# A change to a kernel

A Trainium2 kernel in raw Bass. Each change is traced through the code before it is run; then its result is given, and at the end why.

## The inputs

The reference program's inputs, by name, type and shape:

~~~text
L0_attn_y_all: float32 [8, 2048, 256]
L0_attn_Wq: float32 [256, 256]
L0_attn_bq: float32 [256]
L0_attn_Wk: float32 [256, 256]
L0_attn_bk: float32 [256]
L0_attn_Wv: float32 [256, 256]
L0_attn_bv: float32 [256]
L0_attn_Wo: float32 [256, 256]
L0_attn_bo: float32 [256]
L0_ffn_w_gate: float32 [704, 256]
L0_ffn_w_up: float32 [704, 256]
L0_ffn_w_down: float32 [256, 704]
~~~

## The kernel

This version passes the check below. Parts that the changes do not touch are left out, as marked.

~~~python
import concourse.bass as bass
from concourse import mybir
from contextlib import ExitStack
F32 = mybir.dt.float32
F32R = mybir.dt.float32r
BF16 = mybir.dt.bfloat16
U32 = mybir.dt.uint32
ALU = mybir.AluOpType
ACT = mybir.ActivationFunctionType
AX = mybir.AxisListType
P = 128
BATCH, SEQ, H, INNER = 8, 2048, 256, 704
KH = H // P
TILES = SEQ // P
CHUNK = 4
ROWS = CHUNK * P
CHUNKS = TILES // CHUNK
# ... lines 18 to 21 left out
LAG = 5
# ... lines 23 to 29 left out
FFN_TILES = 2 * INNER // P
def groups(i):
    return i // CHUNK + 1
# ... lines 33 to 41 left out
def program(nc, y, Wq, bq, Wk, bk, Wv, bv, Wo, bo, wg, wu, wd, out):
    ctx = ExitStack()
    with ctx:
        def sb(name, shape, dt=F32):
            return ctx.enter_context(nc.sbuf_tensor(name, shape, dt))
        def sem(name):
            return ctx.enter_context(nc.semaphore(name))
# ... lines 49 to 55 left out
        vbias = sb("vbias", [P, H])
# ... lines 57 to 59 left out
        y_in = sb("y_in", [P, 2 * CHUNK, H])
# ... lines 61 to 63 left out
        v_hi, v_lo = sb("v_hi", [P, TILES, H], F32R), sb("v_lo", [P, TILES, H], F32R)
        pT_hi, pT_lo = sb("pT_hi", [P, 2, ROWS], F32R), sb("pT_lo", [P, 2, ROWS], F32R)
        probs = sb("probs", [P, 2, SEQ])
        yb = sb("yb", [P, 2, H])
# ... lines 68 to 75 left out
        z2, x2 = sb("z2", [P, H]), sb("x2", [P, 2, H])
        chunk_max = sb("chunk_max", [P, CHUNKS])
        table_probe = sb("table_probe", [P, 1])
        row_shift = sb("row_shift", [P, 2])
        neg_max = sb("neg_max", [P, 1])
        exp_bias = sb("exp_bias", [P, 2])
        row_sum, row_inv = sb("row_sum", [P, 2]), sb("row_inv", [P, 1])
# ... lines 83 to 87 left out
        psS = ctx.enter_context(nc.psum_tensor("psS", [P, CHUNKS * ROWS], F32))
        psA = ctx.enter_context(nc.psum_tensor("psA", [P, ROWS], F32))
        psB = ctx.enter_context(nc.psum_tensor("psB", [P, ROWS], F32))
        psC = ctx.enter_context(nc.psum_tensor("psC", [P, ROWS], F32))
        psO = ctx.enter_context(nc.psum_tensor("psO", [P, ROWS], F32))
# ... lines 93 to 100 left out
        y_loaded = [sem(f"y_loaded{n}") for n in range(2)]
        scores_done = sem("scores_done")
        turned_p = sem("turned_p")
        pv_group = sem("pv_group")
        proj_done = sem("proj_done")
        v_done = sem("v_done")
        turned_y = sem("turned_y")
# ... lines 108 to 111 left out
        down_done = sem("down_done")
        exp_done = sem("exp_done")
        pT_hi_set = sem("pT_hi_set")
        proj_hi_set = sem("proj_hi_set")
        v_hi_set = sem("v_hi_set")
# ... lines 117 to 120 left out
        max_part = sem("max_part")
        max_merged = sem("max_merged")
        max_done = sem("max_done")
        pT_lo_set = sem("pT_lo_set")
        proj_lo_set = sem("proj_lo_set")
        v_lo_set = sem("v_lo_set")
        yT_lo_set = sem("yT_lo_set")
        xT_lo_set = sem("xT_lo_set")
        hT_lo_set = sem("hT_lo_set")
        h_done = sem("h_done")
        ln1 = sem("ln1")
# ... lines 132 to 138 left out
        ln2 = sem("ln2")
        x2_done = sem("x2_done")
        yb_set = sem("yb_set")
        y_shift_set = sem("y_shift_set")
        row_shift_set = sem("row_shift_set")
        rstd1_set = sem("rstd1_set")
        rstd2_set = sem("rstd2_set")
# ... lines 146 to 149 left out
        raw = probs[:, :, :].rearrange("p a n -> p (a n)")
# ... lines 151 to 164 left out
        def setup_bank(n):
            return psS[:, (n % SETUP_BANKS) * ROWS:(n % SETUP_BANKS + 1) * ROWS]
        w_banks = []
        for k in range(KH):
            for c in range(-(-FFN_TILES // CHUNK)):
                lo, hi = c * CHUNK, min((c + 1) * CHUNK, FFN_TILES)
                w_banks.append((setup_bank(len(w_banks))[:, 0:(hi - lo) * P],
                                wgu_hi[:, k, lo * P:hi * P], wgu_lo[:, k, lo * P:hi * P]))
# ... lines 173 to 178 left out
        def score_bank(c):
            return psS[:, c * ROWS:(c + 1) * ROWS]
        value_bank, x_bank = score_bank(2), score_bank(3)
# ... lines 182 to 187 left out
        def group_width(i, g):
            return min(CHUNK, i + 1 - g * CHUNK) * P
# ... lines 190 to 193 left out
        def turns(i):
            return divmod(i, TILES)
        def after_tile(it, t, each=1, more=0):
            return it * (TILES * each) + (t * each + more)
        def after_group(it, t, g):
            on, i = turns(t)
            return it * GROUPS_BEFORE[TILES] + (on * GROUPS_BEFORE[TILES] + GROUPS_BEFORE[i] + g)
        def after_piece(it, c, more):
            return it * (KH * CHUNKS) + (KH * c + more)
# ... lines 203 to 210 stand in the diff
            return work if r == CHUNK - 1 else []
        def work_counted(it, kind, which):
            return after_pair(it, which) if kind == "pair" else after_piece(it, which[0], which[1] + 1)
        def work_split(kind):
            return yT_lo_set if kind == "pair" else proj_lo_set
        def pair_cols(pair):
            n = pair % (TILES // 2)
            return slice(n * 2 * P, (n + 1) * 2 * P)
        def after_pair(it, pair):
            return it * (TILES // 2) + pair + 1
        def y_landed(it, t):
            return it * (16 * CHUNKS // 2) + 16 * (t // CHUNK // 2 + 1)
# ... lines 223 to 226 left out
        y_v = y.rearrange("b (c j p) h -> b c p j h", c=CHUNKS, j=CHUNK)
        out_v = out.rearrange("b (i p) h -> (b i) p h", p=P)
        loads_early = 2
        @block.sync
        def _(sp):
            def load(batch, c):
                slot = (c % 2) * CHUNK
                sp.dma_start(y_in[:, slot:slot + CHUNK, :], y_v[batch, c % CHUNKS]).then_inc(y_loaded[c % 2], 16)
            load(0, 0)
            sp.dma_start(blocks(raw_q, H), Wq.rearrange("(k p) n -> p k n", p=P)).then_inc(w_loaded, 16)
            sp.dma_start(blocks(raw_k, H), Wk.rearrange("(k p) n -> p k n", p=P)).then_inc(w_loaded, 16)
            sp.dma_start(blocks(raw_v, H), Wv.rearrange("(k p) n -> p k n", p=P)).then_inc(w_loaded, 16)
            sp.dma_start(blocks(raw_o, H), Wo.rearrange("(k p) n -> p k n", p=P)).then_inc(w_loaded, 16)
            sp.dma_start(raw_bq, bq.rearrange("(k p) -> p k", p=P), allow_slow_non_contiguous=True).then_inc(w_loaded, 16)
            sp.dma_start(raw_bk, bk.rearrange("(k p) -> p k", p=P), allow_slow_non_contiguous=True).then_inc(w_loaded, 16)
            sp.dma_start(raw_bv, bv.rearrange("(k p) -> p k", p=P), allow_slow_non_contiguous=True).then_inc(w_loaded, 16)
            sp.dma_start(raw_bo, bo.rearrange("(a n) -> a n", a=1)).then_inc(w_loaded, 16)
            gu = blocks(raw_gu, H)
            full, rest = divmod(INNER, P)
            sp.dma_start(gu[:, 0:full, :], wg[0:full * P, :].rearrange("(j p) n -> p j n", p=P)).then_inc(ffn_loaded, 16)
            sp.dma_start(gu[0:rest, full, :], wg[full * P:INNER, :]).then_inc(ffn_loaded, 16)
            sp.dma_start(gu[rest:P, full, :], wu[0:P - rest, :]).then_inc(ffn_loaded, 16)
            sp.dma_start(gu[:, full + 1:FFN_TILES, :],
                         wu[P - rest:INNER, :].rearrange("(j p) n -> p j n", p=P)).then_inc(ffn_loaded, 16)
            sp.dma_start(raw_d[:, :].rearrange("p (k n) -> p k n", n=INNER),
# ... lines 252 to 259 stand in the diff
                    load(batches[on], c)
                if t >= LAG or not isinstance(it, int):
                    wait(sp, x2_done, after_tile(it, t - LAG, more=1))
# ... lines 263 to 277 stand in the diff
            pool.memset(ident_bf[:, :], 0.0).then_inc(consts_set, 1)
            pool.memset(mask[:, :], 0.0).then_inc(consts_set, 1)
            pool.memset(minus_half[:, :], -0.5).then_inc(consts_set, 1)
# ... lines 281 to 296 left out
            pool.tensor_tensor(up, up, up_magic, ALU.add).then_inc(up_quant, 1)
            pool.wait_ge(up_quant, 2)
            pool.tensor_tensor(up, up, up_magic, ALU.subtract).then_inc(up_quant, 1)
            pool.wait_ge(up_quant, 3)
            pool.tensor_tensor(blocks(up), blocks(up), spread(wscale[:, 1, :], DW // BLOCK), ALU.mult).then_inc(up_quant, 1)
            def shift_product(it, t):
                wait(pool, y_loaded[(t // CHUNK) % 2], y_landed(it, t))
                wait(pool, row_shift_set, after_tile(it, t))
                pool.tensor_tensor(y_shift[:, :], y_in[:, t % (2 * CHUNK), :], shift_w[:, :],
                                   ALU.mult).then_inc(y_shift_set, 1)
            shift_product(0, 0)
# ... lines 308 to 310 left out
            def short(t):
                return 1 <= t % TILES <= CHUNK
            def h_times_scale(it, tile):
                wait(pool, turned_h, after_tile(it, tile - 2, 2, 2))
                wait(pool, h_quant, after_tile(it, tile, 4, 3))
                pool.tensor_tensor(
                    hq[:, tile % 2, :, 0:HALF].rearrange("p a (b k) -> p a b k", k=BLOCK),
                    hp.rearrange("p (a b k) -> p a b k", a=2, k=BLOCK),
# ... lines 319 to 326 stand in the diff
                    pool.tensor_tensor(xp[:, :], xv[:, :], xp[:, :], ALU.subtract).then_inc(x_quant, 1)
                    wait(pool, x_quant, after_tile(it, t - 2, 4, 3))
# ... lines 329 to 359 stand in the diff
                    parts = h_add, first_rstd, h_subtract, x_div
                else:
                    parts = h_add, h_subtract, h_product, first_rstd, x_div
                for part in parts:
# ... lines 364 to 372 stand in the diff
                if kind == "pair":
                    wait(act, turned_y, work_counted(it, kind, which))
                    act.activation(yT_hi[:, :, pair_cols(which)], psC[:, :].rearrange("p (k n) -> p k n", k=KH),
                                   ACT.Copy).then_inc(yT_hi_set, 1)
                else:
                    wait(act, proj_done, work_counted(it, kind, which))
                    act.activation(piece_dst(which, qT_hi), psC[:, :], ACT.Identity,
                                   bias=qbias[:, which[1]:which[1] + 1]).then_inc(proj_hi_set, 1)
            def sum_shift(it, t):
                wait(act, y_shift_set, after_tile(it, t, more=1))
                act.activation(y_shift[:, :], y_shift[:, :], ACT.Identity, bias=shift_b[:, :],
                               accum_out=row_shift[:, t % 2:t % 2 + 1]).then_inc(row_shift_set, 1)
            act.wait_ge(prep, PREP_ATTN)
            for work in first_work:
                copy_work(0, *work)
            sum_shift(0, 0)
# ... lines 389 to 397 stand in the diff
                        wait(act, pv_group, after_group(it, t - 1, g - 1))
                        slot = (GROUPS_BEFORE[turns(t - 1)[1]] + g) % 2
                        w = group_width(turns(t - 1)[1], g)
                        act.activation(pT_hi[:, slot, 0:w], psAB(g)[:, 0:w], ACT.Copy).then_inc(pT_hi_set, 1)
                def copy_h(a):
                    wait(act, turned_h, after_tile(it, t - 4, 2, a + 1))
                    ps = psA if a == 0 else psB
                    act.activation(hT_hi[:, a, :], ps[:, 0:HPAD], ACT.Copy).then_inc(hT_hi_set, 1)
                def silu(a):
                    wait(act, gate_done, after_tile(it, t - 2, 2, a + 1))
                    wait(act, h_done, after_tile(it, t - 3, 2, a + 1))
                    act.activation(gate[:, a * HALF:(a + 1) * HALF], gate_bank(a)[:, 0:HALF],
# ... lines 410 to 449 stand in the diff
            def link(ins):
                count[0] += 1
                ins.then_inc(prep, 1)
                dve.wait_ge(prep, count[0])
            def split(hi, lo, src):
                link(dve.tensor_copy(hi, src))
                link(dve.tensor_tensor(lo, src, hi.bitcast(F32), ALU.subtract))
            def w_scales(w, n):
                link(dve.tensor_reduce(wamax[:, n, :], blocks(w), AX.X, ALU.max, apply_absolute_value=True))
# ... lines 459 to 467 left out
            def w_add(w, n):
                link(dve.tensor_tensor(w, w, w_magic[:, n, :], ALU.add))
            def w_subtract(w, n):
                link(dve.tensor_tensor(w, w, w_magic[:, n, :], ALU.subtract))
# ... lines 472 to 477 left out
            for k in range(KH):
                for spread_b, b in ((raw_bvb, raw_bv), (raw_bkb, raw_bk)):
                    link(dve.tensor_scalar(spread_b[:, k * P:(k + 1) * P], hq[:, 0, 0, 0:P], b[:, k:k + 1], None,
                                           ALU.add))
            dve.wait_ge(prep_pe, 1)
            link(dve.tensor_scalar(raw_qT, psS[:, 0:KH * H], QSCALE, None, ALU.mult))
            link(dve.tensor_copy(raw_kT, psS[:, ROWS:ROWS + KH * H]))
            link(dve.tensor_copy(raw_vT, psS[:, 2 * ROWS:2 * ROWS + KH * H]))
# ... lines 486 to 494 left out
            split(wqk_hi[:, :, :].rearrange("p k n -> p (k n)"), wqk_lo[:, :, :].rearrange("p k n -> p (k n)"),
                  psS[:, 0:KH * H])
            split(wvo_hi[:, :, :].rearrange("p k n -> p (k n)"), wvo_lo[:, :, :].rearrange("p k n -> p (k n)"),
                  psS[:, ROWS:ROWS + KH * H])
            link(dve.tensor_copy(vbias[:, :], psS[:, 2 * ROWS:2 * ROWS + H]))
            link(dve.tensor_copy(shift_w[:, :], psS[:, 2 * ROWS + H:3 * ROWS]))
            link(dve.tensor_copy(qbias[:, :], psS[:, 3 * ROWS:3 * ROWS + KH]))
            link(dve.tensor_scalar(shift_b[:, :], psS[:, 3 * ROWS + KH:3 * ROWS + KH + 1], 1.0 / H, None, ALU.mult))
            assert count[0] == PREP_ATTN
            def rest_of_work(it, kind, which):
                if kind == "pair":
                    wait(dve, yT_hi_set, work_counted(it, kind, which))
                    dve.tensor_tensor(yT_lo[:, :, pair_cols(which)], psC[:, :].rearrange("p (k n) -> p k n", k=KH),
                                      yT_hi[:, :, pair_cols(which)].bitcast(F32), ALU.subtract).then_inc(yT_lo_set, 1)
                else:
                    wait(dve, proj_hi_set, work_counted(it, kind, which))
                    dve.scalar_tensor_tensor(out=piece_dst(which, qT_lo), in0=psC[:, :],
                                             scalar=qbias[:, which[1]:which[1] + 1],
                                             in1=piece_dst(which, qT_hi).bitcast(F32), op0=ALU.add,
                                             op1=ALU.subtract).then_inc(proj_lo_set, 1)
# ... lines 515 to 530 left out
            w_times_scale(down, 0)
            assert count[0] == PREP_D
# ... lines 533 to 541 stand in the diff
                        slot = (GROUPS_BEFORE[turns(t - 1)[1]] + g) % 2
                        w = group_width(turns(t - 1)[1], g)
                        dve.tensor_tensor(pT_lo[:, slot, 0:w], psAB(g)[:, 0:w], pT_hi[:, slot, 0:w].bitcast(F32),
                                          ALU.subtract).then_inc(pT_lo_set, 1)
                def rest_of_h(a):
                    wait(dve, hT_hi_set, after_tile(it, t - 4, 2, a + 1))
                    ps = psA if a == 0 else psB
                    dve.tensor_tensor(hT_lo[:, a, :], ps[:, 0:HPAD], hT_hi[:, a, :].bitcast(F32),
                                      ALU.subtract).then_inc(hT_lo_set, 1)
# ... lines 551 to 556 left out
                def block_max(done, src, amax):
                    dve.tensor_reduce(amax, blocks(src), AX.X, ALU.max, apply_absolute_value=True).then_inc(done, 1)
# ... lines 559 to 571 left out
                def magics(done, exponent, tile, magic):
                    wait(dve, exponent, after_tile(it, tile, more=1))
                    dve.tensor_scalar(magic, magic, MAGIC, MAGIC, ALU.mult, ALU.max).then_inc(done, 1)
                def h_max(tile, a):
# ... lines 576 to 637 stand in the diff
                if late:
                    wait_stats2()
# ... lines 640 to 642 left out
                    variance2()
                else:
# ... lines 645 to 714 stand in the diff
                pe.matmul(dst, a_hi, b_hi, start=first, stop=False)
                pe.matmul(dst, a_hi, b_lo, start=False, stop=False)
# ... lines 717 to 719 left out
            for n, raw_w in enumerate((raw_q, raw_k, raw_v)):
                for k in range(KH):
                    for m in range(KH):
                        mm = pe.transpose(psS[:, n * ROWS + m * H + k * P:n * ROWS + m * H + (k + 1) * P],
# ... lines 724 to 726 left out
            def product(dst, a, b, extra=None):
                for k in range(KH):
                    mm = pe.matmul(dst, a(k), b(k), start=(k == 0), stop=(k == KH - 1 and extra is None))
                if extra is not None:
# ... lines 731 to 738 left out
            for m in range(KH):
                product(psS[:, m * H:(m + 1) * H], lambda k: block_of(raw_qT, k, m), lambda k: rows_of(raw_kT, k))
                product(psS[:, ROWS + m * H:ROWS + (m + 1) * H], lambda k: block_of(raw_vT, k, m),
                        lambda k: rows_of(raw_o, k))
                product(psS[:, 3 * ROWS + m:3 * ROWS + m + 1], lambda k: block_of(raw_kT, k, m),
                        lambda k: raw_bq[:, k:k + 1])
            product(psS[:, 3 * ROWS + KH:3 * ROWS + KH + 1], lambda k: spread_of(raw_bkb, k),
                    lambda k: raw_bq[:, k:k + 1])
            product(psS[:, 2 * ROWS:2 * ROWS + H], lambda k: spread_of(raw_bvb, k), lambda k: rows_of(raw_o, k),
                    (raw_ones, raw_bo))
            product(psS[:, 2 * ROWS + H:3 * ROWS], lambda k: spread_of(raw_bkb, k),
                    lambda k: rows_of(raw_qT, k)).then_inc(prep_pe, 1)
            def do_work(it, kind, which):
                if kind == "pair":
                    wait(pe, y_loaded[(which // 2) % 2], y_landed(it, 2 * which))
                    for k in range(KH):
                        for j in range(2):
                            mm = pe.transpose(psC[:, (2 * k + j) * P:(2 * k + j + 1) * P],
                                              y_in[:, which % 4 * 2 + j, k * P:(k + 1) * P], ident[:, :])
                    mm.then_inc(turned_y, 1)
                else:
                    c, m = which
                    wait(pe, yT_lo_set, after_pair(it, 2 * c + 1))
                    cols = slice(c % CHUNKS * ROWS, (c % CHUNKS + 1) * ROWS)
# ... lines 763 to 767 left out
            for n, work in enumerate(first_work):
                if n > 0:
                    wait(pe, work_split(first_work[n - 1][0]), work_counted(0, *first_work[n - 1]))
                do_work(0, *work)
# ... lines 772 to 776 left out
            for n in range(GU_BANKS):
                k, c = divmod(n, GU_BANKS // KH)
                wait_bank(n)
                for j in range(c * CHUNK, min((c + 1) * CHUNK, FFN_TILES)):
                    mm = pe.transpose(setup_bank(n)[:, (j % CHUNK) * P:(j % CHUNK + 1) * P],
# ... lines 782 to 784 left out
            for q in range(KD):
# ... lines 786 to 788 left out
                for a in range(2):
                    for m in range(KH):
                        col = m * INNER + a * HALF + q * P
# ... lines 792 to 808 stand in the diff
                        lo, hi = c * ROWS, min((c + 1) * ROWS, (i + 1) * P)
                        diagonal = c == groups(i) - 1
                        for k in range(KH):
                            mm = three(psS[:, lo:hi], qT_hi[:, par, k, q], qT_lo[:, par, k, q],
                                       yT_hi[:, k, lo:hi], yT_lo[:, k, lo:hi], k == 0, k == KH - 1 and not diagonal)
                        if diagonal:
                            mm = pe.matmul(psS[:, hi - P:hi], ident_bf[:, :], mask[:, :], start=False, stop=True)
                        mm.then_inc(scores_done, 1)
                def turn_p(g, freed):
                    if g < n:
                        if g == 0:
                            wait(pe, exp_done, after_tile(it, tp, more=1))
                        wait(pe, *freed)
                        for j in range(g * CHUNK, min((g + 1) * CHUNK, ip + 1)):
                            mm = pe.transpose(psAB(g)[:, (j % CHUNK) * P:(j % CHUNK + 1) * P],
                                              probs[:, tp % 2, j * P:(j + 1) * P], ident[:, :])
                        mm.then_inc(turned_p, 1)
                def with_v(g):
                    if 0 <= g < n:
# ... lines 828 to 834 stand in the diff
                        slot = (GROUPS_BEFORE[ip] + g) % 2
                        for j in range(g * CHUNK, min((g + 1) * CHUNK, ip + 1)):
                            cols = slice((j % CHUNK) * P, (j % CHUNK + 1) * P)
                            mm = three(psO[:, 0:H], pT_hi[:, slot, cols], pT_lo[:, slot, cols],
                                       v_hi[:, j, :], v_lo[:, j, :], j == 0, j == ip)
# ... lines 840 to 846 left out
                def half(dst, col):
                    for k in range(KH):
                        ks = slice(k * P, (k + 1) * P)
                        mm = three(dst[:, 0:HALF], xT_hi[:, ks], xT_lo[:, ks],
# ... lines 851 to 862 stand in the diff
                            wait(pe, work_split(work[m - 1][0]), work_counted(it, *work[m - 1]))
                        elif t > 0 and chunk_work(t - 1):
                            wait(pe, work_split(chunk_work(t - 1)[-1][0]), work_counted(it, *chunk_work(t - 1)[-1]))
                        do_work(it, *work[m])
# ... lines 867 to 869 left out
                turn_p(2, (pT_lo_set, after_group(it, tp, 1)))
                if n > 2:
                    with_v(1)
                next_chunk(1)
                turn_p(3, (pT_lo_set, after_group(it, tp, 2)))
# ... lines 875 to 881 stand in the diff
                    for k in range(KH):
                        cols = slice(i * P, (i + 1) * P)
# ... lines 884 to 895 stand in the diff
                        mm = pe.transpose(x_bank[:, k * P:(k + 1) * P], xq[:, k * P:(k + 1) * P], ident[:, :])
                    mm.then_inc(turned_x, 1)
# ... lines 898 to 922 stand in the diff
                        mm = three(psO[:, 0:H], hT_hi[:, a, js], hT_lo[:, a, js], wd_hi[:, j, :], wd_lo[:, j, :],
                                   j == 0, j == 2 * KD - 1)
                    mm.then_inc(down_done, 1)
# ... lines 926 to 934 stand in the diff
    import numpy as _np
    import concourse.bacc as _bacc
# ... lines 937 to 945 left out
    args.append(nc.dram_tensor("out_0", (BATCH, SEQ, H), F32, kind="ExternalOutput").ap())
# ... lines 947 to 949 left out
~~~

## The check

Each version is built for the chip and then run in the instruction-level simulator with its race detector on. The run must end, and the outputs must be finite and agree with the reference within bounds. A version can fail by a data race, a semaphore race, a deadlock, NaN or inf, wrong values, a read of memory that it has not written, or a refusal by the build. The simulator fills memory that was never written with NaN and refuses most reads of bytes that still belong to an earlier tile. The race detector takes semaphore waits and drains, with what follows from them, as order. Queue order serves between TensorE's matmuls and transposes, except in the row-tile case below; on another engine it does not order a compute instruction's write after an earlier compute instruction's read, whatever the distance. It also counts as data races, when nothing orders them, two engines on one PSUM bank and 32-partition quadrant, reads included; two matmuls from different row tiles of one tiling mode into one bank and quadrant; and two Pool instructions in which different Q7 cores both read or both write the same 16 partitions, the cores being counted from each operand's start partition. A wait on an engine's compute instruction covers its earlier compute instructions. Most reads of SBUF or PSUM bytes last written under another tensor's name are refused, padding included.

## Change 1, to the kernel above

~~~diff
--- before.py
+++ after.py
@@ -203,8 +203,12 @@
         def wait(eng, semaphore, value):
             if not (isinstance(value, int) and value <= 0):
                 eng.wait_ge(semaphore, value)
-        def chunk_work(t):
+        def exists(tile, end):
+            return tile >= 0 and (end is None or tile < end)
+        def chunk_work(t, end=None):
             c, r = t // CHUNK + 1, t % CHUNK
+            if not exists(c * CHUNK, end):
+                return []
             work = [("pair", 2 * c), ("pair", 2 * c + 1), ("piece", (c, 0)), ("piece", (c, 1))]
             if c % CHUNKS:
                 return [work[r]]
@@ -252,8 +256,8 @@
                          wd.rearrange("(k p) n -> p k n", p=P)).then_inc(ffn_loaded, 16)
             for c in range(1, loads_early):
                 load(0, c)
-            def step(it, t, batches):
-                if t % CHUNK == CHUNK - 1:
+            def step(it, t, batches, end=None):
+                if t % CHUNK == CHUNK - 1 and (end is None or (t // CHUNK + loads_early) * CHUNK < end):
                     wait(sp, yb_set, after_tile(it, t, more=1))
                     c = t // CHUNK + loads_early
                     on = c // CHUNKS
@@ -263,15 +267,15 @@
                     sp.dma_start(out_v[after_tile(it, t - LAG)], x2[:, (t - LAG) % 2, :]).then_inc(stored[(t - LAG) % 2], 16)
             for t in range(LAG):
                 step(0, t, {0: 0})
-            with sp.Fori(1, BATCH + 1) as nth:
-                batches = {-1: nth - 1, 0: sp.snap(nth % BATCH)}
+            with sp.Fori(1, BATCH) as nth:
                 for t in range(LAG - TILES, LAG):
-                    step(nth, t, batches)
+                    step(nth, t, {-1: nth - 1, 0: nth})
+            for t in range(LAG, LAG + TILES):
+                step(BATCH - 1, t, {0: BATCH - 1}, end=TILES)
             for n in range(2):
                 sp.wait_ge(stored[n], 16 * (BATCH * TILES // 2 + 1))
-            total_loads = loads_early + (BATCH * TILES + LAG) // CHUNK
             for n in range(2):
-                sp.wait_ge(y_loaded[n], 16 * ((total_loads + 1 - n) // 2))
+                sp.wait_ge(y_loaded[n], 16 * (BATCH * CHUNKS // 2))
         @block.gpsimd
         def _(pool):
             pool.memset(ident[:, :], 0.0).then_inc(consts_set, 1)
@@ -319,8 +323,10 @@
                     hscale[:, tile % 2, :].rearrange("p (a b) -> p a b", a=2).unsqueeze(3)
                     .broadcast_to([P, 2, HALF // BLOCK, BLOCK]),
                     ALU.mult).then_inc(h_quant, 1)
-            def step(it, t):
-                if t >= 2:
+            def step(it, t, end=None):
+                def has(lag):
+                    return exists(t - lag, end)
+                if has(2):
                     wait(pool, x_magic, after_tile(it, t - 2, more=1))
                     pool.tensor_tensor(xv[:, :], xv[:, :], xp[:, :], ALU.add).then_inc(x_quant, 1)
                     wait(pool, x_quant, after_tile(it, t - 2, 4, 2))
@@ -329,31 +335,32 @@
                     wait(pool, turned_x, after_tile(it, t - 3, more=1))
                     pool.tensor_tensor(blocks(xq[:, :]), blocks(xp[:, :]), spread(xscale[:, t % 2, :], H // BLOCK),
                                        ALU.mult).then_inc(x_quant, 1)
-                if t >= 4 and short(t - 1):
+                if has(4) and short(t - 1):
                     h_times_scale(it, t - 4)
-                if t >= 3:
+                if has(3):
                     quant_div(h_quant, it, t - 3, hv, h, hinv[:, :], INNER // BLOCK, h_scale, 5)
-                shift_product(it, t + 1)
-                if t >= 5:
+                if has(-1):
+                    shift_product(it, t + 1)
+                if has(5):
                     wait(pool, ln2, after_tile(it, t - 5, 4, 4))
                     pool.tensor_tensor(rstd2[:, :], ve2[:, :], minus_half[:, :], ALU.pow).then_inc(rstd2_set, 1)
                 def h_add():
-                    if t >= 3:
+                    if has(3):
                         wait(pool, h_magic, after_tile(it, t - 3, more=1))
                         pool.tensor_tensor(hv, hv, hp, ALU.add).then_inc(h_quant, 1)
                 def h_subtract():
-                    if t >= 3:
+                    if has(3):
                         wait(pool, h_quant, after_tile(it, t - 3, 4, 2))
                         pool.tensor_tensor(hp, hv, hp, ALU.subtract).then_inc(h_quant, 1)
                 def h_product():
-                    if t >= 3:
+                    if has(3):
                         h_times_scale(it, t - 3)
                 def first_rstd():
-                    if t >= 1:
+                    if has(1):
                         wait(pool, ln1, after_tile(it, t - 1, 5, 5))
                         pool.tensor_tensor(rstd1[:, :], ve1[:, :], minus_half[:, :], ALU.pow).then_inc(rstd1_set, 1)
                 def x_div():
-                    if t >= 1:
+                    if has(1):
                         quant_div(x_quant, it, t - 1, xv[:, :], x1[:, (t - 1) % 4, :], xinv[:, :], H // BLOCK,
                                   x_scale, 4)
                 if short(t):
@@ -364,9 +371,11 @@
                     part()
             for t in range(LAG):
                 step(0, t)
-            with pool.Fori(0, BATCH) as it:
+            with pool.Fori(0, BATCH - 1) as it:
                 for t in range(LAG, LAG + TILES):
                     step(it, t)
+            for t in range(LAG, LAG + TILES):
+                step(BATCH - 1, t, end=TILES)
         @block.scalar
         def _(act):
             def copy_work(it, kind, which):
@@ -389,9 +398,11 @@
             for n, (bank, hi, _) in enumerate(w_banks):
                 act.wait_ge(prep_pe, 3 + n)
                 act.activation(hi, bank, ACT.Copy).then_inc(w_hi_set, 1)
-            def step(it, t):
+            def step(it, t, end=None):
+                def has(lag):
+                    return exists(t - lag, end)
                 on, i = turns(t)
-                n = groups(turns(t - 1)[1]) if t >= 1 else 0
+                n = groups(turns(t - 1)[1]) if has(1) else 0
                 def copy_p(g):
                     if g < n:
                         wait(act, turned_p, after_group(it, t - 1, g + 1))
@@ -410,40 +421,46 @@
                                    ACT.Silu).then_inc(silu_done, 1)
                 copy_p(0)
                 copy_p(1)
-                wait(act, max_done, after_tile(it, t, more=1))
-                wait(act, turned_p, after_group(it, t - 1, 0))
-                act.activation(probs[:, t % 2, 0:(i + 1) * P], psS[:, 0:(i + 1) * P], ACT.Exp,
-                               bias=exp_bias[:, t % 2:t % 2 + 1],
-                               accum_out=row_sum[:, t % 2:t % 2 + 1]).then_inc(exp_done, 1)
-                work = chunk_work(t)
+                if has(0):
+                    wait(act, max_done, after_tile(it, t, more=1))
+                    wait(act, turned_p, after_group(it, t - 1, 0))
+                    act.activation(probs[:, t % 2, 0:(i + 1) * P], psS[:, 0:(i + 1) * P], ACT.Exp,
+                                   bias=exp_bias[:, t % 2:t % 2 + 1],
+                                   accum_out=row_sum[:, t % 2:t % 2 + 1]).then_inc(exp_done, 1)
+                work = chunk_work(t, end)
                 if len(work) > 1:
                     copy_work(it, *work[0])
                 copy_p(2)
                 if len(work) > 1:
                     copy_work(it, *work[1])
                 copy_p(3)
-                wait(act, v_done, after_tile(it, t, more=1))
-                act.activation(v_hi[:, i, :], value_bank[:, 0:H], ACT.Copy).then_inc(v_hi_set, 1)
-                if t >= 2:
+                if has(0):
+                    wait(act, v_done, after_tile(it, t, more=1))
+                    act.activation(v_hi[:, i, :], value_bank[:, 0:H], ACT.Copy).then_inc(v_hi_set, 1)
+                if has(2):
                     wait(act, turned_x, after_tile(it, t - 2, more=1))
                     act.activation(xT_hi[:, :], x_bank[:, 0:H], ACT.Copy).then_inc(xT_hi_set, 1)
                 for item in work[0:1] if len(work) == 1 else work[2:3]:
                     copy_work(it, *item)
-                sum_shift(it, t + 1)
-                if t >= 4:
+                if has(-1):
+                    sum_shift(it, t + 1)
+                if has(4):
                     copy_h(0)
                     copy_h(1)
                 if len(work) > 3:
                     copy_work(it, *work[3])
-                if t >= 2:
+                if has(2):
                     silu(0)
                     silu(1)
+                if has(2) and has(-1):
                     act.activation(table_probe[:, :], minus_half[:, :], ACT.Exp)
             for t in range(LAG):
                 step(0, t)
-            with act.Fori(0, BATCH) as it:
+            with act.Fori(0, BATCH - 1) as it:
                 for t in range(LAG, LAG + TILES):
                     step(it, t)
+            for t in range(LAG, LAG + TILES):
+                step(BATCH - 1, t, end=TILES)
         @block.vector
         def _(dve):
             count = [0]
@@ -533,9 +550,11 @@
             for n, (bank, hi, lo) in enumerate(w_banks):
                 dve.wait_ge(w_hi_set, n + 1)
                 dve.tensor_tensor(lo, bank, hi.bitcast(F32), ALU.subtract).then_inc(w_lo_set, 1)
-            def step(it, t):
+            def step(it, t, end=None):
+                def has(lag):
+                    return exists(t - lag, end)
                 on, i = turns(t)
-                n = groups(turns(t - 1)[1]) if t >= 1 else 0
+                n = groups(turns(t - 1)[1]) if has(1) else 0
                 def rest_of_p(g):
                     if g < n:
                         wait(dve, pT_hi_set, after_group(it, t - 1, g + 1))
@@ -576,62 +595,67 @@
                     wait(dve, h_done, after_tile(it, tile, 2, a + 1))
                     n = HALF // BLOCK
                     block_max(h_scale, h[:, a * HALF:(a + 1) * HALF], hamax[:, a * n:(a + 1) * n])
-                if t >= 3:
+                if has(3):
                     gated(t - 3, 1)
                     h_max(t - 3, 1)
-                if t >= 2:
+                if has(2):
                     exponents(x_exponent, x_quant, t - 2, xv[:, :], xp[:, :])
                 h_factors = (h_scale, t - 3, 5, hamax[:, :], hscale[:, (t - 3) % 2, :], hdiv[:, :], hinv[:, :])
-                if t >= 3:
+                if has(3):
                     block_scale(*h_factors)
-                if t >= 2:
+                if has(2):
                     magics(x_magic, x_exponent, t - 2, xp[:, :])
-                if t >= 3:
+                if has(3):
                     block_div(*h_factors)
-                if t >= 5:
+                if has(5):
+                    if not has(0):
+                        wait(dve, x2_done, after_tile(it, t - 6, more=1))
                     wait(dve, down_done, after_tile(it, t - 5, more=1))
                     dve.tensor_tensor(z2[:, :], psO[:, 0:H], x1[:, (t - 5) % 4, :], ALU.add).then_inc(ln2, 1)
                 rest_of_p(0)
-                if t >= 3:
+                if has(3):
                     block_inv(*h_factors)
                 rest_of_p(1)
-                for c in range(groups(i)):
-                    wait(dve, scores_done, after_group(it, t, c + 1))
-                    lo, hi = c * ROWS, min((c + 1) * ROWS, (i + 1) * P)
-                    dve.tensor_reduce(chunk_max[:, c:c + 1], psS[:, lo:hi], AX.X, ALU.max).then_inc(max_part, 1)
-                wait(dve, max_part, after_group(it, t, groups(i)))
-                dve.tensor_reduce(neg_max[:, :], chunk_max[:, 0:groups(i)], AX.X, ALU.max,
-                                  negate=True).then_inc(max_merged, 1)
-                if t >= 5:
+                if has(0):
+                    for c in range(groups(i)):
+                        wait(dve, scores_done, after_group(it, t, c + 1))
+                        lo, hi = c * ROWS, min((c + 1) * ROWS, (i + 1) * P)
+                        dve.tensor_reduce(chunk_max[:, c:c + 1], psS[:, lo:hi], AX.X, ALU.max).then_inc(max_part, 1)
+                    wait(dve, max_part, after_group(it, t, groups(i)))
+                    dve.tensor_reduce(neg_max[:, :], chunk_max[:, 0:groups(i)], AX.X, ALU.max,
+                                      negate=True).then_inc(max_merged, 1)
+                if has(5):
                     wait(dve, ln2, after_tile(it, t - 5, 4, 1))
                     dve.bn_stats(st2[:, :], z2[:, :]).then_inc(ln2, 1)
-                wait(dve, max_merged, after_tile(it, t, more=1))
-                wait(dve, row_shift_set, after_tile(it, t, more=1))
-                shift = row_shift[:, t % 2:t % 2 + 1]
-                dve.tensor_scalar(exp_bias[:, t % 2:t % 2 + 1], neg_max[:, :], shift, shift,
-                                  ALU.subtract, ALU.add).then_inc(max_done, 1)
-                wait(dve, y_loaded[(t // CHUNK) % 2], y_landed(it, t))
-                if t % CHUNK == CHUNK - 1:
-                    wait(dve, turned_y, after_pair(it, 2 * (t // CHUNK) + 1))
-                dve.tensor_tensor(yb[:, t % 2, :], y_in[:, t % (2 * CHUNK), :], vbias[:, :], ALU.add).then_inc(yb_set, 1)
-                work = chunk_work(t)
+                if has(0):
+                    wait(dve, max_merged, after_tile(it, t, more=1))
+                    wait(dve, row_shift_set, after_tile(it, t, more=1))
+                    shift = row_shift[:, t % 2:t % 2 + 1]
+                    dve.tensor_scalar(exp_bias[:, t % 2:t % 2 + 1], neg_max[:, :], shift, shift,
+                                      ALU.subtract, ALU.add).then_inc(max_done, 1)
+                    wait(dve, y_loaded[(t // CHUNK) % 2], y_landed(it, t))
+                    if t % CHUNK == CHUNK - 1:
+                        wait(dve, turned_y, after_pair(it, 2 * (t // CHUNK) + 1))
+                    dve.tensor_tensor(yb[:, t % 2, :], y_in[:, t % (2 * CHUNK), :], vbias[:, :], ALU.add).then_inc(yb_set, 1)
+                work = chunk_work(t, end)
                 def rest_of_v():
-                    wait(dve, v_hi_set, after_tile(it, t, more=1))
-                    dve.tensor_tensor(v_lo[:, i, :], value_bank[:, 0:H], v_hi[:, i, :].bitcast(F32),
-                                      ALU.subtract).then_inc(v_lo_set, 1)
+                    if has(0):
+                        wait(dve, v_hi_set, after_tile(it, t, more=1))
+                        dve.tensor_tensor(v_lo[:, i, :], value_bank[:, 0:H], v_hi[:, i, :].bitcast(F32),
+                                          ALU.subtract).then_inc(v_lo_set, 1)
                 def rest_of_x():
-                    if t >= 2:
+                    if has(2):
                         wait(dve, xT_hi_set, after_tile(it, t - 2, more=1))
                         dve.tensor_tensor(xT_lo[:, :], x_bank[:, 0:H], xT_hi[:, :].bitcast(F32),
                                           ALU.subtract).then_inc(xT_lo_set, 1)
                 def wait_stats2():
-                    if t >= 5:
+                    if has(5):
                         wait(dve, ln2, after_tile(it, t - 5, 4, 2))
                 def mean2():
-                    if t >= 5:
+                    if has(5):
                         dve.bn_aggr(mv2[:, :], st2[:, :]).then_inc(ln2, 1)
                 def variance2():
-                    if t >= 5:
+                    if has(5):
                         wait(dve, ln2, after_tile(it, t - 5, 4, 3))
                         dve.tensor_scalar(ve2[:, :], mv2[:, 1:2], EPS, None, ALU.add).then_inc(ln2, 1)
                 late = n <= 1
@@ -645,70 +669,72 @@
                     if len(work) > 1:
                         rest_of_work(it, *work[0])
                     wait_stats2()
-                    if t >= 3:
+                    if has(3):
                         exponents(h_exponent, h_quant, t - 3, hv, hp)
                     mean2()
                     rest_of_p(2)
                     variance2()
                     if len(work) > 1:
                         rest_of_work(it, *work[1])
-                    if t >= 3:
+                    if has(3):
                         magics(h_magic, h_exponent, t - 3, hp)
                     rest_of_p(3)
                     rest_of_v()
                     rest_of_x()
                 for item in work[0:1] if len(work) == 1 else work[2:3]:
                     rest_of_work(it, *item)
-                if late and t >= 3:
+                if late and has(3):
                     exponents(h_exponent, h_quant, t - 3, hv, hp)
-                if t >= 1:
+                if has(1):
                     wait(dve, exp_done, after_tile(it, t - 1, more=1))
                     dve.reciprocal(row_inv[:, :], row_sum[:, (t - 1) % 2:(t - 1) % 2 + 1]).then_inc(ln1, 1)
                     wait(dve, pv_group, after_group(it, t, 0))
                     wait(dve, ln1, after_tile(it, t - 1, 5, 1))
                     dve.scalar_tensor_tensor(out=z1[:, :], in0=psO[:, 0:H], scalar=row_inv[:, :],
                                              in1=yb[:, (t - 1) % 2, :], op0=ALU.mult, op1=ALU.add).then_inc(ln1, 1)
-                if late and t >= 3:
+                if late and has(3):
                     magics(h_magic, h_exponent, t - 3, hp)
-                if t >= 1:
+                if has(1):
                     wait(dve, ln1, after_tile(it, t - 1, 5, 2))
                     dve.bn_stats(st1[:, :], z1[:, :]).then_inc(ln1, 1)
                     wait(dve, ln1, after_tile(it, t - 1, 5, 3))
-                if t >= 4:
+                if has(4):
                     rest_of_h(0)
-                if t >= 1:
+                if has(1):
                     dve.bn_aggr(mv1[:, :], st1[:, :]).then_inc(ln1, 1)
-                if t >= 4:
+                if has(4):
                     rest_of_h(1)
-                if t >= 1:
+                if has(1):
                     wait(dve, ln1, after_tile(it, t - 1, 5, 4))
                     dve.tensor_scalar(ve1[:, :], mv1[:, 1:2], EPS, None, ALU.add).then_inc(ln1, 1)
                 if len(work) > 3:
                     rest_of_work(it, *work[3])
-                if t >= 5:
+                if has(5):
                     wait(dve, rstd2_set, after_tile(it, t - 5, more=1))
                     wait(dve, stored[(t - 5) % 2], it * (16 * TILES // 2) + 16 * ((t - 5) // 2 + 1))
                     dve.tensor_scalar(x2[:, (t - 5) % 2, :], z2[:, :], mv2[:, 0:1], rstd2[:, :],
                                       ALU.subtract, ALU.mult).then_inc(x2_done, 1)
-                if t >= 1:
+                if has(1):
                     wait(dve, rstd1_set, after_tile(it, t - 1, more=1))
                     dve.tensor_scalar(x1[:, (t - 1) % 4, :], z1[:, :], mv1[:, 0:1], rstd1[:, :],
                                       ALU.subtract, ALU.mult).then_inc(x1_done, 1)
-                if t >= 2:
+                if has(2):
                     gated(t - 2, 0)
-                if t >= 1:
+                if has(1):
                     wait(dve, x1_done, after_tile(it, t - 1, more=1))
                     block_max(x_scale, x1[:, (t - 1) % 4, :], xamax[:, :])
-                if t >= 2:
+                if has(2):
                     h_max(t - 2, 0)
-                if t >= 1:
+                if has(1):
                     for part in (block_scale, block_div, block_inv):
                         part(x_scale, t - 1, 4, xamax[:, :], xscale[:, (t - 1) % 2, :], xdiv[:, :], xinv[:, :])
             for t in range(LAG):
                 step(0, t)
-            with dve.Fori(0, BATCH) as it:
+            with dve.Fori(0, BATCH - 1) as it:
                 for t in range(LAG, LAG + TILES):
                     step(it, t)
+            for t in range(LAG, LAG + TILES):
+                step(BATCH - 1, t, end=TILES)
         @block.tensor
         def _(pe):
             def three(dst, a_hi, a_lo, b_hi, b_lo, first, last):
@@ -792,17 +818,19 @@
                         mm = pe.transpose(setup_bank(n)[0:rows, a * H + m * P:a * H + (m + 1) * P],
                                           raw_d[:, col:col + rows], ident[:, :])
                 mm.then_inc(prep_pe, 1)
-            def step(it, t):
+            def step(it, t, end=None):
+                def has(lag):
+                    return exists(t - lag, end)
                 on, i = turns(t)
                 tp = t - 1
-                n = groups(turns(tp)[1]) if t >= 1 else 0
+                n = groups(turns(tp)[1]) if has(1) else 0
                 ip = turns(tp)[1]
                 def scores():
                     wait(pe, proj_lo_set, after_piece(it, t // CHUNK, KH))
                     q = slice((i % CHUNK) * P, (i % CHUNK + 1) * P)
                     par = (t // CHUNK) % 2
                     for c in range(groups(i)):
-                        if t >= 3:
+                        if has(3):
                             wait(pe, h_done if c % 2 else silu_done, after_tile(it, t - 3, 2, c // 2 + 1))
                         elif c == 0:
                             wait(pe, exp_done, after_tile(it, t - 1, more=1))
@@ -828,7 +856,7 @@
                         wait(pe, pT_lo_set, after_group(it, tp, g + 1))
                         if g == 0:
                             wait(pe, v_lo_set, after_tile(it, tp, more=1))
-                            if t >= 5:
+                            if has(5):
                                 wait(pe, ln2, after_tile(it, t - 5, 4, 1))
                             else:
                                 wait(pe, ln1, after_tile(it, t - 2, 5, 2))
@@ -851,12 +879,13 @@
                                    wgu_hi[:, k, col:col + HALF], wgu_lo[:, k, col:col + HALF], k == 0, k == KH - 1)
                     return mm
                 before = pT_lo_set, after_group(it, t - 1, 0)
-                last_a = (hT_lo_set, after_tile(it, t - 5, 2, 1)) if t >= 5 else before
-                last_b = (hT_lo_set, after_tile(it, t - 5, 2, 2)) if t >= 5 else before
+                last_a = (hT_lo_set, after_tile(it, t - 5, 2, 1)) if has(5) else before
+                last_b = (hT_lo_set, after_tile(it, t - 5, 2, 2)) if has(5) else before
                 turn_p(0, last_a)
                 turn_p(1, last_b)
-                scores()
-                work = chunk_work(t)
+                if has(0):
+                    scores()
+                work = chunk_work(t, end)
                 def next_chunk(m):
                     if m < len(work):
                         if m > 0:
@@ -875,7 +904,7 @@
                 def values():
                     if groups(i) > 2:
                         wait(pe, exp_done, after_tile(it, t, more=1))
-                    if t >= 3:
+                    if has(3):
                         wait(pe, silu_done, after_tile(it, t - 3, 2, 2))
                     else:
                         wait(pe, v_lo_set, after_tile(it, t - 1, more=1))
@@ -884,12 +913,12 @@
                         mm = three(value_bank[:, 0:H], yT_hi[:, k, cols], yT_lo[:, k, cols],
                                    wvo_hi[:, k, :], wvo_lo[:, k, :], k == 0, k == KH - 1)
                     mm.then_inc(v_done, 1)
-                if n == 2 and groups(i) > 2:
+                last_first = n == 2 and groups(i) > 2
+                if last_first:
                     with_v(n - 1)
+                if has(0):
                     values()
-                else:
-                    values()
-                if t >= 2:
+                if has(2):
                     wait(pe, x_quant, after_tile(it, t - 2, 4, 4))
                     wait(pe, h_done, after_tile(it, t - 3, 2, 2))
                     for k in range(KH):
@@ -898,25 +927,31 @@
                 next_chunk(2)
                 if n > 3:
                     with_v(2)
-                if not (n == 2 and groups(i) > 2):
+                if not last_first:
                     with_v(n - 1)
-                if t >= 4:
+                if has(4):
                     wait(pe, h_quant, after_tile(it, t - 4, 4, 4))
-                    wait(pe, pT_lo_set, after_group(it, t, 0))
+                    if has(1):
+                        wait(pe, pT_lo_set, after_group(it, t, 0))
                     turn_h(0)
                     turn_h(1)
                 next_chunk(3)
-                if t >= 2:
+                if has(2):
                     wait(pe, xT_lo_set, after_tile(it, t - 2, more=1))
-                    wait(pe, exp_done, after_tile(it, t, more=1))
+                    if has(0):
+                        wait(pe, exp_done, after_tile(it, t, more=1))
                     half(gate_bank(0), 0).then_inc(gate_done, 1)
                     half(up_bank(0), INNER).then_inc(up_done, 1)
-                    wait(pe, v_lo_set, after_tile(it, t, more=1))
+                    if has(0):
+                        wait(pe, v_lo_set, after_tile(it, t, more=1))
                     half(gate_bank(1), HALF).then_inc(gate_done, 1)
                     half(up_bank(1), INNER + HALF).then_inc(up_done, 1)
-                if t >= 4:
+                if has(4):
                     wait(pe, hT_lo_set, after_tile(it, t - 4, 2, 2))
-                    wait(pe, ln1, after_tile(it, t - 1, 5, 2))
+                    if has(1):
+                        wait(pe, ln1, after_tile(it, t - 1, 5, 2))
+                    else:
+                        wait(pe, ln2, after_tile(it, t - 5, 4, 1))
                     for j in range(2 * KD):
                         a, r = divmod(j, KD)
                         js = slice(r * P, (r + 1) * P)
@@ -926,9 +961,11 @@
             pe.wait_ge(w_lo_set, len(w_banks))
             for t in range(LAG):
                 step(0, t)
-            with pe.Fori(0, BATCH) as it:
+            with pe.Fori(0, BATCH - 1) as it:
                 for t in range(LAG, LAG + TILES):
                     step(it, t)
+            for t in range(LAG, LAG + TILES):
+                step(BATCH - 1, t, end=TILES)
 _INS = ["L0_attn_y_all", "L0_attn_Wq", "L0_attn_bq", "L0_attn_Wk", "L0_attn_bk", "L0_attn_Wv", "L0_attn_bv",
         "L0_attn_Wo", "L0_attn_bo", "L0_ffn_w_gate", "L0_ffn_w_up", "L0_ffn_w_down"]
 def kernel(**inputs):
~~~

### Trace

1. Hunks in order.
- `exists`, `chunk_work(t, end)`: empty when `c * CHUNK >= end`; touches psC, `turned_y`, `proj_done`, `yT_lo_set`, `proj_lo_set`.
- SP: loads gated; `Fori(1, BATCH)` plus a static tail `it=7, t=5..20`; final `y_loaded` count 256.
- Pool, ACT: `t >= k` becomes `has(k)`; `shift_product`, `sum_shift`, `table_probe` under `has(-1)`; exp and `v_hi` under `has(0)`; same tail.
- DVE: max, `exp_bias`, `yb`, `v_lo` under `has(0)`; new `x2_done` wait before `z2`.
- PE: `scores`, `values` and the `exp_done`, `v_lo_set`, `pT_lo_set`, `ln1` waits gated; new `ln2` wait; psS, psA, psB, psO.
No new buffer, operand or opcode.

2. Coverage. With `end=None`, `has(k)` equals `t >= k`. The loop `it=0..6` ends at tile 6·16+20 = 116 = 7·16+4, and the tail goes on at `t=5`. In the tail, t=15 loses lag −1; t=16 has lags 1–5, t=17 lags 2–5, t=18 lags 3–5, t=19 lags 4–5, t=20 lag 5.

3. SP counts. The loop stores tiles 0..111, the tail 112..127, so the `stored` total is unchanged. Loads for `nth=7`: t=−9 gives c=−1 (batch 6, chunk 3); t=−5, −1, 3 give chunks 0, 1, 2 of batch 7. Tail t=7 gives c=3 with 12<16, loaded; t=11 gives 16<16, skipped. That is 32 loads, 16 per semaphore, 256 each, equal to `16 * (BATCH * CHUNKS // 2)`. The largest consumer wait, `y_landed(7, 15)` = 224+32 = 256, agrees. The batch index stays within 0..7.

4. Is any count waited for and no longer produced?
- `chunk_work` is empty from t=12 on all three engines. `scores` at t=15 wants `proj_lo_set` 56+6+2 = 64, and 8 batches × 8 pieces give 64. `turned_y` at t=15 wants 56+7+1 = 64 of 64.
- At t=16, `after_group(7, 16, 0)` is seven batches of groups plus one more, the full total, for `pv_group` and `pT_lo_set`; step 16 still turns the four groups of tile 15.
- `row_shift_set`, `exp_done`, `v_lo_set`, `max_done` are wanted for tiles ≤15 only. `with_v(-1)` at n=0 is stopped by `0 <= g < n`.
- Pool: t=17..20 are `short`. Tile 14's product runs at t=18 and tile 15's at t=19 under `has(4) and short(t - 1)`, which meets PE's `h_quant, after_tile(it, t - 4, 4, 4)` in the same steps.
PE lines 867–869 and the rest of DVE's `late` branch are left out. Among the printed waits none starves.

5. New waits. `x2_done, after_tile(it, t - 6, more=1)` at t=16 is 112+11 = 123, the increment of tile 10's `x2`, issued earlier on DVE in step 15. PE's `ln2, after_tile(it, t - 5, 4, 1)` at t=17 is 448+49 = 497, the `z2` add of step 17, which needs `down_done` from PE's step 16. Both point backwards and form no cycle.

6. psS banks after `scores` and `values` vanish. Their waits on `silu_done` and `h_done` for tile t−3 go too. The definitions of `gate_bank` and `up_bank` are left out; the alternation `h_done if c % 2 else silu_done` indicates gate 0, up 0, gate 1, up 1 in banks 0..3. Can `half(gate_bank(0), 0)` at t=16 or 17 overwrite a bank still being read for tile t−3? PE keeps `wait(pe, h_done, after_tile(it, t - 3, 2, 2))` under `has(2)`, ahead of the `x_bank` transposes and all four halves. That increment belongs to the second `gated` and covers the first, so banks 1 and 3 are free. `gated` consumes `gate`, the output of `silu`; its body is left out, and a wait there on the second `silu` covers both ACT reads of banks 0 and 2. Bank 3's `xT_hi`, `xT_lo` reads are closed by `wait(pe, xT_lo_set, after_tile(it, t - 2, more=1))`. The dropped `exp_done` and `v_lo_set` waits guarded reads that steps 16 and 17 no longer make, and step 15 still waits for its own.

7. psA and psB. From t=17, n=0, so `turn_p` no longer waits on `last_a`, `last_b`, and the `pT_lo_set` wait is gated off. Does `turn_h` at t=17 hit `rest_of_h` of tile 12? PE's step 16 ended with `wait(pe, hT_lo_set, after_tile(it, t - 4, 2, 2))` for tile 12, and `rest_of_h` itself waited on `hT_hi_set`. Both readers are finished; t=18 and 19 follow the same chain. `hT_hi` and `hT_lo` are rewritten after `turned_h`, whose transposes follow the previous down matmuls; the Trainium skill's page "TensorE: Matmul & The Clock Gate" states that matmuls start and end in program order.

8. psO. The Trainium skill's page "PSUM — Partial Sum Buffer" warns that two engines on one bank and quadrant collide whatever the addresses. At t=16: `z2` read, `with_v(0)` after `ln2`, `z1` after `pv_group`, down after `ln1`. At t=17..19 the only reader before the down matmuls is `z2`, and the new `ln2` wait orders it. At t=20 `z2` reads after `down_done` and PE writes nothing more.

9. Same-engine write after read on DVE, with `max_part`, `max_merged`, `ln1`, `x1_done` waits gone.
- `z2` is read by the previous step's `x2` instruction. The `x1_done` wait covered this up to t=17; for t=18..20 the new `x2_done` wait is what orders it.
- `st2` and `mv2` are each written after an `ln2` wait on an instruction later than their last DVE reader. Pool's read of `ve2` was met by `rstd2_set` a step earlier, and its `rstd2` write waits `ln2` count 4.
- `row_inv`, `z1`, `mv1` at t=16 sit behind step 15's `x1_done` wait. `x1` slot (16−1)%4 = 3, read by `z2` for tile 11, is covered by the `ln2` waits of step 16.
- `h`, `hinv`, `hscale`, `hp` depend on `exponents(h_exponent, h_quant, t - 3, ...)` and the `h_scale` chain. Those bodies are left out, but all except `h_max(t - 2, 0)`, under `has(2)`, carry `has(3)`, which holds in every step that still writes these buffers and in the step before.

10. Pool and ACT neighbours. Skipping `shift_product(16)` drops waits that guarded only `y_shift` and `y_in`, neither touched again by Pool. `hq` is written after `turned_h` of tile−2, `xq` after `turned_x` of t−3, `hv` after the product's `h_quant` count 3 wait. `silu` keeps its `h_done` wait, and `table_probe` is last written at t=14. `late` is true at t=17..20 both with the old n=1 and the new n=0, so DVE's order there is the same.

11. Weighing. All 128 tiles are computed and stored, the counts balance, and each removed wait is either unneeded or replaced by a printed line. The riskiest accesses are the psO down matmuls at t=17..19, closed by the new `ln2` wait, and the gate banks at t=16, 17, closed by `h_done, after_tile(it, t - 3, 2, 2)` through the unprinted `gated`. A data race from a left-out helper is the main remaining possibility, then a build refusal on `nth` as an index. The version is expected to pass.

Verdict before the run: it passes the check (chance of passing: 80 in 100).

### Result

The version passed the check.

## Why change 1 passed

A near version failed with a data race:

~~~text
RaceCondition: Single-core race (core 0)
WRITE(z2) without proper synchronization with prior op READ(z2) which is DVE instruction #5031, but this WRITE is only synchronized with DVE instructions through #5030.
Prior Instruction I-5841 : DVE TensorScalarPtr wait:S[stored1]>=1008 out=[dt.float32@x2_set+256:[[512, 128], [1, 256]]] in=[dt.float32@z2_set:[[256, 128], [1, 256]], dt.float32@mv2_set:[[2, 128], [1, 1]], dt.float32@rstd2_set:[[1, 128], [1, 1]]] op0=AluOpType.subtract reverse0=False op1=AluOpType.mult reverse1=False apply_transpose=False is_tensor_scalar_addr=False is_scalar_tensor_tensor=False is_tensor_tensor_scan=False negate_second_output=False  update:S[x2_done]++1
[cut]
~~~

From that version to this one:

~~~diff
--- before.py
+++ after.py
@@ -609,4 +609,6 @@
                     block_div(*h_factors)
                 if has(5):
+                    if not has(0):
+                        wait(dve, x2_done, after_tile(it, t - 6, more=1))
                     wait(dve, down_done, after_tile(it, t - 5, more=1))
                     dve.tensor_tensor(z2[:, :], psO[:, 0:H], x1[:, (t - 5) % 4, :], ALU.add).then_inc(ln2, 1)
~~~

The tail at `it = BATCH - 1` skips every stage past `end=TILES`, so the DVE waits gated by `has(0)` and `has(1)` vanish. The most exposed buffer is `z2`, which has one slot. `dve.tensor_scalar(x2[...], z2[:, :], ...)` reads it in step t−1, and `dve.tensor_tensor(z2[:, :], psO[:, 0:H], ...)` rewrites it in step t.

The deciding rule comes from the check: off TensorE, queue order does not order a compute instruction's write after an earlier compute instruction's read, and a wait on an engine's compute instruction covers its earlier compute instructions. In ordinary steps `wait(dve, x1_done, ...)` under `has(1)` names an instruction issued after the `x2` read. Its last use is t=16, which protects the write at t=17.

The hunk's `wait(dve, x2_done, after_tile(it, t - 6, more=1))` names the reader itself: 112+(t−5), so 123 to 127 for t=16 to 20.

The near version lacks it, and its message is WRITE(z2) against READ(z2). `stored1>=1008` is 896+16·7, so t−5 = 13 and the reader is in step 18. The writer is cut off; it is likely the `z2` add of step 19, where `x2_done` 126 is now awaited. The write was synchronized through #5030, one short of the reader #5031. The write at t=18 was likely covered by a wait in `h_max` or `block_scale`, still run under `has(3)`. Chip behaviour is not run.

The trace in hindsight. Step 9 decided it by naming the `z2` write after read and the `x2_done` wait that closes it. Its range, "for t=18..20 the new `x2_done` wait is what orders it", is slightly wide: the near version's first report has its reader in step 18, so its write at t=18 was ordered without that line, and the exposure likely begins at t=19. The counts in steps 2 to 5 recount correctly (116, 256, 64, 123, 497).

Step 11 ranked psO and the gate banks as riskiest and left `z2` out. Steps 4, 6, 9 and 10 rested on left-out lines (PE lines 867 to 869, `gated`, `gate_bank`, `exponents`, `quant_div`). The pass settles those doubts for the checker, and also the doubt over `nth` as an index.

To carry over. When a pipelined raw Bass loop gets a peeled tail whose stages are gated off, take each single-slot buffer that a non-TensorE engine still reads and rewrites, and find, step by step through the tail, a surviving wait on the reader or a later compute instruction of that engine. Waits that covered it only incidentally disappear with their stages.
